# Clean-up of names, unused semaphores and a repeated constant, with a one-step shift in the interleaved second layernorm of the attention phase

A Trainium2 kernel in raw Bass, reviewed for correctness before it was run.

## The reference

~~~python
import numpy as np
import jax
import jax.numpy as jnp
def _softmax(x, axis=-1):
    return jax.nn.softmax(x, axis=axis)
def _gelu(x):
    return jax.nn.gelu(x, approximate=True)
def _silu(x):
    return jax.nn.silu(x)
def _sigmoid(x):
    return jax.nn.sigmoid(x)
def _layernorm(x, axis=-1, eps=1e-05):
    m = jnp.mean(x, axis=axis, keepdims=True)
    v = jnp.var(x, axis=axis, keepdims=True)
    return (x - m) / jnp.sqrt(v + eps)
def _scatter_add(tgt, idx, src, axis=0):
    return tgt.at[idx].add(src)
def _segment_sum(src, seg, n):
    return jax.ops.segment_sum(src, seg, n)
kernel_name = 'mk_seq_preln_d1_jaxref_r4_dba53b'
def setup_inputs(seed: int=0):
    np.random.seed(seed)
    _w = jnp.asarray
    def _L0_attn_setup():
        import jax, jax.numpy as jnp
        import numpy as np
        H = 256
        NH = 16
        HD = H // NH
        def rotate_half(x):
            x1, x2 = jnp.split(x, 2, axis=-1)
            return jnp.concatenate((-x2, x1), axis=-1)
        def apply_rope(q, k, cos, sin):
            q = q.astype(jnp.bfloat16)
            k = k.astype(jnp.bfloat16)
            cos = cos.astype(jnp.bfloat16)[None, None]
            sin = sin.astype(jnp.bfloat16)[None, None]
            n_prefix = q.shape[-2] - cos.shape[-2]
            q_pre, q_pat = jnp.split(q, [n_prefix], axis=-2)
            k_pre, k_pat = jnp.split(k, [n_prefix], axis=-2)
            q_pat = q_pat * cos + rotate_half(q_pat) * sin
            k_pat = k_pat * cos + rotate_half(k_pat) * sin
            q = jnp.concatenate([q_pre, q_pat], axis=-2).astype(jnp.float32)
            k = jnp.concatenate([k_pre, k_pat], axis=-2).astype(jnp.float32)
            return (q, k)
        key = jax.random.key(seed)
        ks = jax.random.split(key, 12)
        B, T, P = (16, 1029, 256)
        s = 1.0 / np.sqrt(H)
        return {'hidden_states': jax.random.normal(ks[0], (B, T, H), dtype=jnp.float32), 'cos': jax.random.uniform(ks[1], (P, HD), dtype=jnp.float32, minval=-1.0, maxval=1.0), 'sin': jax.random.uniform(ks[2], (P, HD), dtype=jnp.float32, minval=-1.0, maxval=1.0), 'wq': jax.random.normal(ks[3], (H, H), dtype=jnp.float32) * s, 'bq': jax.random.normal(ks[4], (H,), dtype=jnp.float32) * 0.01, 'wk': jax.random.normal(ks[5], (H, H), dtype=jnp.float32) * s, 'wv': jax.random.normal(ks[6], (H, H), dtype=jnp.float32) * s, 'bv': jax.random.normal(ks[7], (H,), dtype=jnp.float32) * 0.01, 'wo': jax.random.normal(ks[8], (H, H), dtype=jnp.float32) * s, 'bo': jax.random.normal(ks[9], (H,), dtype=jnp.float32) * 0.01}
    _L0_attn_in = _L0_attn_setup()
    def _L0_ffn_setup():
        import jax, jax.numpy as jnp
        import numpy as np
        B, S, D = (4, 1024, 256)
        E, F_EXP = (16, 512)
        F_C = 2.0
        F_SH = 512
        key = jax.random.key(seed)
        ks = jax.random.split(key, 8)
        s = 0.02
        return {'hidden_states': jax.random.normal(ks[0], (B, S, D), jnp.float32), 'gate_w': jax.random.normal(ks[1], (E, D), jnp.float32) * s, 'Wg': jax.random.normal(ks[2], (E, F_EXP, D), jnp.float32) * s, 'Wu': jax.random.normal(ks[3], (E, F_EXP, D), jnp.float32) * s, 'Wd': jax.random.normal(ks[4], (E, D, F_EXP), jnp.float32) * s, 'Ws_g': jax.random.normal(ks[5], (F_SH, D), jnp.float32) * s, 'Ws_u': jax.random.normal(ks[6], (F_SH, D), jnp.float32) * s, 'Ws_d': jax.random.normal(ks[7], (D, F_SH), jnp.float32) * s}
    _L0_ffn_in = _L0_ffn_setup()
    _d = {'L0_attn_hidden_states': _L0_attn_in['hidden_states'], 'L0_attn_cos': _L0_attn_in['cos'], 'L0_attn_sin': _L0_attn_in['sin'], 'L0_attn_wq': _L0_attn_in['wq'], 'L0_attn_bq': _L0_attn_in['bq'], 'L0_attn_wk': _L0_attn_in['wk'], 'L0_attn_wv': _L0_attn_in['wv'], 'L0_attn_bv': _L0_attn_in['bv'], 'L0_attn_wo': _L0_attn_in['wo'], 'L0_attn_bo': _L0_attn_in['bo'], 'L0_ffn_gate_w': _L0_ffn_in['gate_w'], 'L0_ffn_Wg': _L0_ffn_in['Wg'], 'L0_ffn_Wu': _L0_ffn_in['Wu'], 'L0_ffn_Wd': _L0_ffn_in['Wd'], 'L0_ffn_Ws_g': _L0_ffn_in['Ws_g'], 'L0_ffn_Ws_u': _L0_ffn_in['Ws_u'], 'L0_ffn_Ws_d': _L0_ffn_in['Ws_d']}
    _x0 = _d['L0_attn_hidden_states']
    _d['L0_attn_hidden_states'] = jax.random.normal(jax.random.fold_in(jax.random.key(seed), 1), (8, 1024, 256), dtype=_x0.dtype)
    del _x0
    return _d
def reference(L0_attn_hidden_states, L0_attn_cos, L0_attn_sin, L0_attn_wq, L0_attn_bq, L0_attn_wk, L0_attn_wv, L0_attn_bv, L0_attn_wo, L0_attn_bo, L0_ffn_gate_w, L0_ffn_Wg, L0_ffn_Wu, L0_ffn_Wd, L0_ffn_Ws_g, L0_ffn_Ws_u, L0_ffn_Ws_d):
    def _L0_attn_ref(hidden_states, cos, sin, wq, bq, wk, wv, bv, wo, bo):
        import jax, jax.numpy as jnp
        import numpy as np
        H = 256
        NH = 16
        HD = H // NH
        def rotate_half(x):
            x1, x2 = jnp.split(x, 2, axis=-1)
            return jnp.concatenate((-x2, x1), axis=-1)
        def apply_rope(q, k, cos, sin):
            q = q.astype(jnp.bfloat16)
            k = k.astype(jnp.bfloat16)
            cos = cos.astype(jnp.bfloat16)[None, None]
            sin = sin.astype(jnp.bfloat16)[None, None]
            n_prefix = q.shape[-2] - cos.shape[-2]
            q_pre, q_pat = jnp.split(q, [n_prefix], axis=-2)
            k_pre, k_pat = jnp.split(k, [n_prefix], axis=-2)
            q_pat = q_pat * cos + rotate_half(q_pat) * sin
            k_pat = k_pat * cos + rotate_half(k_pat) * sin
            q = jnp.concatenate([q_pre, q_pat], axis=-2).astype(jnp.float32)
            k = jnp.concatenate([k_pre, k_pat], axis=-2).astype(jnp.float32)
            return (q, k)
        B, T, _ = hidden_states.shape
        q = (hidden_states @ wq + bq).reshape(B, T, NH, HD).transpose(0, 2, 1, 3)
        k = (hidden_states @ wk).reshape(B, T, NH, HD).transpose(0, 2, 1, 3)
        v = (hidden_states @ wv + bv).reshape(B, T, NH, HD).transpose(0, 2, 1, 3)
        q, k = apply_rope(q, k, cos, sin)
        scale = 1.0 / jnp.sqrt(jnp.float32(HD))
        scores = jnp.einsum('bhqd,bhkd->bhqk', q, k) * scale
        attn = jax.nn.softmax(scores, axis=-1)
        out = jnp.einsum('bhqk,bhkd->bhqd', attn, v)
        out = out.transpose(0, 2, 1, 3).reshape(B, T, H)
        return out @ wo + bo
    def _L0_ffn_ref(hidden_states, gate_w, Wg, Wu, Wd, Ws_g, Ws_u, Ws_d):
        import jax, jax.numpy as jnp
        import numpy as np
        B, S, D = (4, 1024, 256)
        E, F_EXP = (16, 512)
        F_C = 2.0
        F_SH = 512
        b, s, d = hidden_states.shape
        e = gate_w.shape[0]
        cap = int(s * F_C / e)
        logits = jnp.einsum('bsd,ed->bse', hidden_states, gate_w)
        scores = jax.nn.softmax(logits, axis=-1).transpose(0, 2, 1)
        topk_w, topk_idx = jax.lax.top_k(scores, cap)
        x_tok = jnp.take_along_axis(hidden_states[:, None, :, :], topk_idx[..., None], axis=2)
        g = jnp.einsum('becd,efd->becf', x_tok, Wg)
        u = jnp.einsum('becd,efd->becf', x_tok, Wu)
        h = jax.nn.gelu(g, approximate=False) * u
        eo = jnp.einsum('becf,edf->becd', h, Wd) * topk_w[..., None]
        offs = (jnp.arange(b) * s)[:, None, None]
        flat_idx = (topk_idx + offs).reshape(-1)
        flat = jnp.zeros((b * s, d), hidden_states.dtype)
        flat = flat.at[flat_idx].add(eo.reshape(-1, d))
        out = flat.reshape(b, s, d)
        gs = jnp.einsum('bsd,fd->bsf', hidden_states, Ws_g)
        us = jnp.einsum('bsd,fd->bsf', hidden_states, Ws_u)
        shared = jnp.einsum('bsf,df->bsd', jax.nn.gelu(gs, approximate=False) * us, Ws_d)
        return out + shared
    x = L0_attn_hidden_states
    x = x + _L0_attn_ref(_layernorm(x, axis=-1), L0_attn_cos, L0_attn_sin, L0_attn_wq, L0_attn_bq, L0_attn_wk, L0_attn_wv, L0_attn_bv, L0_attn_wo, L0_attn_bo)
    x = x + _L0_ffn_ref(_layernorm(x, axis=-1), L0_ffn_gate_w, L0_ffn_Wg, L0_ffn_Wu, L0_ffn_Wd, L0_ffn_Ws_g, L0_ffn_Ws_u, L0_ffn_Ws_d)
    return x
_drawn_inputs = setup_inputs
def setup_inputs(seed=0):
    import zlib
    import numpy as np
    out = dict(_drawn_inputs(seed))
    spreads = {}
    factors = {'L0_attn_bq': 32.985,
     'L0_attn_bv': 5.825,
     'L0_attn_bo': 5.496,
     'L0_ffn_gate_w': 8.0,
     'L0_ffn_Wg': 8.0,
     'L0_ffn_Wu': 8.0,
     'L0_ffn_Wd': 8.0,
     'L0_ffn_Ws_g': 8.0,
     'L0_ffn_Ws_u': 8.0,
     'L0_ffn_Ws_d': 8.0}
    for name, (base, spread) in spreads.items():
        noise = np.random.default_rng([zlib.crc32(name.encode()), seed]).standard_normal(out[name].shape)
        drawn = base * np.exp(spread * noise) if base else spread * noise
        out[name] = jnp.asarray(drawn.astype(out[name].dtype))
    for name, factor in factors.items():
        out[name] = (out[name] * factor).astype(out[name].dtype)
    return out
~~~

## The kernel before

This version passed the check below.

Parts that the change does not touch are left out, as marked.

~~~python
import concourse.bass as bass
from concourse import mybir
from contextlib import ExitStack
F32 = mybir.dt.float32
BF16 = mybir.dt.bfloat16
FR = mybir.dt.float32r
I32 = mybir.dt.int32
U32 = mybir.dt.uint32
ALU = mybir.AluOpType
ACT = mybir.ActivationFunctionType
AX = mybir.AxisListType
P = 128
QUAD = 32
EPS = 1e-5
NEWTON_STEPS = 3
RSQRT_MAGIC = float(0x5F3759DF)
D, F, E = 256, 512, 16
class Tally:
    def __init__(self, sem, base=0):
        self.sem, self.base, self.n = sem, base, 0
    def inc(self, instruction):
        instruction.then_inc(self.sem, 1)
# ... lines 23 to 38 left out
RSQRT_STEPS = 3 + 3 * NEWTON_STEPS
# ... lines 40 to 45 left out
def attention(nc, d, ident, SC, B):
    H, NH, HD = 256, 16, 16
    T = 1024
    TT = T // P
    G = NH // 4
    KH = H // P
    NQ = T // 512
    STEPS = NQ * TT
    ROPE_TILES = 2
    SC_TILES = 4 * TT
    HALF = SC_TILES // NQ
    LEAD = 8
    ST_BANKS = 3
    P_STEPS = 2
    def scores(grp, a, z):
        return [("sc", grp, n % HALF // (TT // NQ), n // HALF * (TT // NQ) + n % (TT // NQ)) for n in range(a, z)]
    def last_score(grp, qh):
        return ("sc", grp, 3, TT // NQ * (qh + 1) - 1)
    def slot_items(g, prev, more):
        t = g + 1
        base = (scores(g, HALF + LEAD, SC_TILES) + scores(t, 0, 3) + [("nm", g, 1)] + scores(t, 3, HALF + 4)
                + [("nm", t, 0)] + scores(t, HALF + 4, HALF + LEAD))
        steps = [[] for _ in range(STEPS)]
        for n, item in enumerate(base):
            steps[n * STEPS // len(base)].append(item)
        extra = {3: [("ot", g - 1, 1)], 11: [("ot", g, 0)]}
        more_items = [{1: [("qkT", 2)], 4: [("aot", 0, 1)], 5: [("aot", 1, 1)], 10: [("proj", 0)], 12: [("proj", 1)]},
                      {0: [("qkT", 3)], 2: [("xt", 0, 1)], 4: [("xt", 1, 1)], 9: [("qk", 0, 1)], 12: [("qk", 1, 1)], 14: [("qk", 2, 1)]},
                      {0: [("qk", 3, 1)], 8: [("qkT", G)], 9: [("x2t", 0)], 13: [("x2t", 1)]},
                      {1: [("qkT", G + 1)], 5: [("lg", 0)], 6: [("lg", 1)]}][g]
        for s, items in more_items.items():
            extra[s] = extra.get(s, []) + items
        for s, items in extra.items():
            steps[s] = items + steps[s]
        def kept(i):
            if not more and (i[0] in ("xt", "qk") or (i[0] in ("sc", "nm", "qkT") and i[1] >= G)):
                return False
            return prev or not (i[0] in ("aot", "proj", "x2t", "lg") or i[:2] == ("ot", -1))
        return [[i for i in st if kept(i)] for st in steps]
    PRO = ([("xt", 0, 0), ("xt", 1, 0)] + [("qk", n, 0) for n in (3, 0, 1, 2)] + [("qkT", 0), ("qkT", 1), ("v", 0), ("v", 1)]
           + scores(0, 0, HALF + 4) + [("nm", 0, 0)] + scores(0, HALF + 4, HALF + LEAD))
    TAIL = [("ot", -1, 1), ("aot", 0, 0), ("aot", 1, 0), ("proj", 0), ("proj", 1), ("x2t", 0), ("x2t", 1), ("lg", 0), ("lg", 1)]
    def split_late(item):
        return item[0] in ("xt", "aot") and item[2] == 1
    def by_scalar(item):
        return split_late(item) or item[0] == "x2t"
    KINDS = {"all": lambda item: True, "vector": lambda item: not by_scalar(item), "scalar": by_scalar,
             "split": split_late}
    class Turn:
        def __init__(self, b, prev=False, more=False):
            self.kind = b if isinstance(b, str) else "turn"
            self.slots = [slot_items(g, prev, more) for g in range(G)] if self.kind == "turn" else []
            self.flush = [("v", 0), ("v", 1)] if more else []
            self.order = {"prologue": PRO, "tail": TAIL,
# ... lines 100 to 129 left out
    with ctx:
        def sb(name, shape, dt):
            return ctx.enter_context(nc.sbuf_tensor("sb_" + name, shape, dt))
        def sem(name):
            return ctx.enter_context(nc.semaphore(name))
        identb = sb("identb", [P, P], BF16)
        WH = sb("WH", [P, KH, 4 * H], FR)
        WL = sb("WL", [P, KH, 4 * H], FR)
# ... lines 138 to 144 left out
        XA = sb("XA", [P, TT, H], F32)
        XR = sb("XR", [P, TT, H], F32)
        XN = sb("XN", [P, TT, H], F32)
        XN2 = sb("XN2", [P, TT, H], F32)
        XH = sb("XH", [P, KH, T], FR)
        XL = sb("XL", [P, KH, T], FR)
        XT = sb("XT", [P, KH, T], F32)
        AH = sb("AH", [P, KH, T], FR)
        AL = sb("AL", [P, KH, T], FR)
        QP = sb("QP", [P, TT, NH, QUAD], BF16)
        KP = sb("KP", [P, TT, NH, QUAD], BF16)
        QS = sb("QS", [P, T], BF16)
        KT = [sb(f"KT{g}", [P, T], BF16) for g in range(G)]
        QM = [[sb(f"QM{g}{j}", [P, T], BF16) for j in range(4)] for g in range(G)]
        VA = sb("VA", [P, TT, NH, QUAD], F32)
        PR = [sb(f"PR{n}", [P, 4, 512], F32) for n in range(P_STEPS)]
        OT = sb("OT", [P, 512], F32)
        AO = sb("AO", [P, TT, H], F32)
        W_raw = AO[:].rearrange("p a c -> p (a c)").rearrange("p (k n) -> p k n", k=KH)
        NS = sb("NS", [12, T], BF16)
        MX = sb("MX", [P, 2, 4, TT], F32)
        NM = sb("NM", [P, TT, 4, 3], BF16)
        nmr = sb("nmr", [P, 4, TT], F32)
        RD = sb("RD", [P, 2, 4, 4], F32)
        stats = sb("stats", [P, TT, 6], F32)
        mv = [sb(f"mv{n}", [P, TT, 2], F32) for n in range(2)]
        rstd = [sb(f"rstd{n}", [P, TT], F32) for n in range(2)]
        nt1 = sb("nt1", [P, TT], F32)
        nt2 = sb("nt2", [P, TT], F32)
        shifted = sb("shifted", [P, TT, E], F32)
        powers = sb("powers", [P, TT, E], F32)
        top = sb("top", [P, TT], F32)
        total = sb("total", [P, TT], F32)
        rt1 = sb("rt1", [P, ROPE_TILES, NH, HD], BF16)
        rt2 = sb("rt2", [P, ROPE_TILES, NH, HD], BF16)
        credit = sb("credit", [P, 2], F32)
        dve_scratch = sb("dve_scratch", [P, 1], F32)
        pool_scratch = sb("pool_scratch", [P, 2], F32)
        ring = [ctx.enter_context(nc.psum_tensor(f"ring{i}", [P, 2, 512], F32)) for i in range(2)]
        st_bank = [ctx.enter_context(nc.psum_tensor(f"st{i}", [P, 512], F32)) for i in range(ST_BANKS)]
        pv_bank = ctx.enter_context(nc.psum_tensor("pv", [P, 512], F32))
        ident_in = sem("ident_in")
        const_in = sem("const_in")
        w_in = sem("w_in")
        xa_in = sem("xa_in")
        xr_in = sem("xr_in")
        x1_out = sem("x1_out")
        xn2_ready = [sem(f"xn2_ready{h}") for h in range(2)]
        xn2_out = sem("xn2_out")
        wh_ready = sem("wh_ready")
        wl_ready = sem("wl_ready")
        high_ready = sem("high_ready")
        split_ready = sem("split_ready")
        shifted_ready = sem("shifted_ready")
        powers_ready = sem("powers_ready")
        const_ready = sem("const_ready")
        fills = sem("fills")
        bias_added = sem("bias_added")
        xn_ready = [sem(f"xn_ready{h}") for h in range(2)]
        rstd_ready = [sem(f"rstd_ready{n}") for n in range(2)]
        ring_full = sem("ring_full")
        vector_freed = sem("vector_freed")
        scalar_freed = sem("scalar_freed")
        rope_done = sem("rope_done")
        qm_in = sem("qm_in")
        nm_ready = sem("nm_ready")
        nm_in = sem("nm_in")
        st_full = sem("st_full")
        st_free = sem("st_free")
        pv_done = sem("pv_done")
        ot_ready = sem("ot_ready")
        dve_own = sem("dve_own")
        pool_own = sem("pool_own")
        N_CONST = 6
        block = ctx.enter_context(nc.Block())
        @block.sync
        def _(sp):
            def rows(name, b):
                return d[name][bass.ds(b * T, T), :].rearrange("(i p) h -> p i h", p=P)
            sp.dma_start(XA[:], rows("x", 0)).then_inc(xa_in, 16)
            sp.dma_start(ident[:], d["ident"]).then_inc(ident_in, 16)
            for n, name in enumerate(("wq", "wk", "wv", "wo")):
                sp.dma_start(W_raw[:, :, H * n:H * n + H], d[name].rearrange("(k p) n -> p k n", p=P)).then_inc(w_in, 16)
# ... lines 228 to 251 left out
            def store_xn2(b):
                for h in range(2):
                    sp.wait_ge(xn2_ready[h], b + 1)
                sp.dma_start(rows("xn2", b), XN2[:]).then_inc(xn2_out, 16)
            def turn(b, prev, more):
                t = Turn(b, prev, more)
                if more:
# ... lines 259 to 277 left out
            turns(sp, turn)
            sp.wait_ge(vector_freed, Turn("tail").vector_done(("proj", 1)))
            store_x1(B - 1)
            store_xn2(B - 1)
# ... lines 282 to 285 left out
        def _(pool):
# ... lines 287 to 290 left out
            own.inc(nc.gpsimd.memset(VA[:], 0.0))
            own.wait(pool)
            nc.gpsimd.memset(VA[:, :, :, HD:HD + 1], 1.0).then_inc(fills, 1)
            def settle(column=0):
                nc.gpsimd.tensor_tensor(pool_scratch[:, column:column + 1], ident[:, 0:1], ident[:, 0:1], ALU.mult)
            def add_bias(b):
                pool.wait_ge(xr_in, 16 * (b + 1))
                nc.gpsimd.tensor_tensor(XR[:], XR[:], b_o[:].unsqueeze(1).to_broadcast([P, TT, H]),
                                        ALU.add).then_inc(bias_added, 1)
            def rope(b, own, after):
                pool.wait_ge(vector_freed, after)
                for n, A in enumerate((QP, KP)):
                    if n:
                        pool.wait_ge(rope_done, 2 * b + 1)
                    a = A[:, TT - ROPE_TILES:TT, :, 0:HD]
                    h = HD // 2
# ... lines 307 to 310 left out
                    own.inc(nc.gpsimd.tensor_tensor(rt2[:, :, :, h:HD], a[:, :, :, 0:h], over(sinb, h, HD), ALU.mult))
                    own.wait(pool)
                    nc.gpsimd.tensor_tensor(a, rt1[:], rt2[:], ALU.add).then_inc(rope_done, 1)
            ROPE_INCS = 2
            def negated_maxima(grp, qh, own, after):
                pool.wait_ge(vector_freed, after)
                settle()
                c = slice(TT // NQ * qh, TT // NQ * (qh + 1))
# ... lines 319 to 321 left out
                for n in range(2):
                    own.wait(pool)
                    settle()
                    own.inc(nc.gpsimd.tensor_copy(part[n], rest))
                    own.wait(pool)
                    own.inc(nc.gpsimd.tensor_tensor(rest, rest, part[n], ALU.subtract))
                own.wait(pool)
                settle()
                nc.gpsimd.tensor_copy(part[2], rest).then_inc(nm_ready, 1)
            NM_INCS = 5
            def split(t, item, own):
                hi, lo = (XH, XL) if item[0] == "xt" else (AH, AL)
                c = slice(512 * item[1], 512 * item[1] + 512)
                pool.wait_ge(scalar_freed, t.upto(item, "scalar"))
                settle(1)
                own.inc(nc.gpsimd.tensor_copy(hi[:, :, c], XT[:, :, c]))
                own.wait(pool)
                nc.gpsimd.tensor_tensor(lo[:, :, c], XT[:, :, c], hi[:, :, c].bitcast(F32),
                                        ALU.subtract).then_inc(split_ready, 1)
            SPLIT_INCS = 1
            def normalise(n, count, out, src, ready, own):
                pool.wait_ge(rstd_ready[n], count)
                for h in range(2):
                    i = slice(TT // 2 * h, TT // 2 * (h + 1))
                    shape = [P, TT // 2, H]
                    own.inc(nc.gpsimd.tensor_tensor(out[:, i, :], src[:, i, :], mv[n][:, i, 0:1].to_broadcast(shape),
                                                    ALU.subtract))
                    own.wait(pool)
                    nc.gpsimd.tensor_tensor(out[:, i, :], out[:, i, :], rstd[n][:, i].unsqueeze(2).to_broadcast(shape),
                                            ALU.mult).then_inc(ready[h], 1)
            NORMALISE_INCS = 2
            pool.wait_ge(ident_in, 16)
            pool.wait_ge(const_in, 16 * N_CONST)
            pool.wait_ge(const_ready, 1)
            pro = Turn("prologue")
            rope(0, own, pro.vector_done(("qk", 3, 0)))
            negated_maxima(0, 0, own, pro.vector_done(last_score(0, 0)))
            HEAD = own.n
            PER_FIRST = ROPE_INCS + NQ * G * NM_INCS + 2 * SPLIT_INCS + NORMALISE_INCS
            PER = PER_FIRST + 2 * SPLIT_INCS + NORMALISE_INCS
            assert HEAD == 1 + ROPE_INCS + NM_INCS
            def turn(b, prev, more):
                t = Turn(b, prev, more)
                own = Tally(pool_own, HEAD + (PER_FIRST + (b - 1) * PER if prev else 0))
# ... lines 366 to 382 left out
        def _(dve):
# ... lines 384 to 422 left out
            LN_INCS = 2 * TT + RSQRT_STEPS - 1
            GATE_INCS = 3 + 2
            OT_INCS = 1
            def consume(item, t, b, own):
                dve.wait_ge(ring_full, t.upto(item))
                R = ring[t.pair(item)]
                kind = item[0]
                if kind in ("xt", "aot"):
                    hi, lo = (XH, XL) if kind == "xt" else (AH, AL)
                    c = slice(512 * item[1], 512 * item[1] + 512)
                    dve.wait_ge(high_ready, item[1] + 1 + (2 if kind == "aot" else 0))
                    out = nc.vector.tensor_tensor(lo[:, :, c], R[:], hi[:, :, c].bitcast(F32), ALU.subtract)
                elif kind == "qk":
# ... lines 436 to 491 left out
            dve.wait_ge(ident_in, 16)
            nc.vector.tensor_copy(identb[:], ident[:])
            dve.wait_ge(const_in, 16 * N_CONST)
            nc.vector.tensor_copy(cosb[:], cs_in[:, 0])
# ... lines 496 to 498 left out
                                    ALU.mult).then_inc(const_ready, 1)
            for item in PRO:
                consume(item, Turn("prologue"), 0, own)
            HEAD = own.n
            PER_FIRST = LN_INCS + (2 * G - 1) * OT_INCS
            PER = PER_FIRST + LN_INCS + GATE_INCS + OT_INCS
            def turn(b, prev, more):
                t = Turn(b, prev, more)
                own = Tally(dve_own, HEAD + (PER_FIRST + (b - 1) * PER if prev else 0))
                norm_steps = [0, 0]
                for g in range(G):
                    for s in range(STEPS):
                        for item in t.slots[g][s]:
                            if not by_scalar(item):
                                consume(item, t, b, own)
                            for n, wanted, start in ((0, more, 7), (1, prev, STEPS + 6)):
                                k = norm_steps[n]
                                if wanted and g * STEPS + s >= start and k < RSQRT_STEPS:
                                    if k < RSQRT_STEPS - 1:
                                        own.inc(rstd_step(n, k, own))
                                    else:
                                        rstd_step(n, k, own).then_inc(rstd_ready[n], 1)
                                    norm_steps[n] += 1
                        if more and g == 0:
                            if s == 1:
                                own.wait(dve)
                                dve.wait_ge(xa_in, 16 * (b + 2))
                                settle()
                            if s in (1, 3, 5, 6):
                                n = (1, 3, 5, 6).index(s)
                                statistics(0, XA, (2 * n, 2 * n + 1), own)
                        if prev and g == 1:
                            if s == 1:
                                x1_stands(t.vector_done(("proj", 1)), own)
                            if s in (1, 2, 3, 4):
                                statistics(1, XR, (2 * (s - 1), 2 * (s - 1) + 1), own)
                        if prev and (g, s) == (3, 9):
                            finish_gates(b - 1, own)
                for item in t.flush:
# ... lines 538 to 545 left out
            for half in range(2):
                consume(("proj", half), tail, B, own)
                x1_stands(tail.vector_done(("proj", half)), own)
                statistics(1, XR, range(TT // 2 * half, TT // 2 * (half + 1)), own)
            own.wait(dve)
            dve.wait_ge(xn2_out, 16 * (B - 1))
            settle()
            normalise(1, XN2, XR, xn2_ready, own)
            for item in TAIL[5:]:
                if not by_scalar(item):
                    consume(item, tail, B, own)
            finish_gates(B - 1, own)
        @block.scalar
        def _(act):
            act.wait_ge(w_in, 64)
            nc.scalar.copy(WH[:], W_raw[:]).then_inc(wh_ready, 1)
            act.wait_ge(ident_in, 16)
            nc.scalar.activation(credit[:, 0:1], ident[:, 0:1], ACT.Exp).then_inc(st_free, ST_BANKS)
            nc.scalar.activation(credit[:, 1:2], ident[:, 0:1], ACT.Exp).then_inc(ot_ready, 1)
            def evacuate(b, half):
                act.wait_ge(pv_done, G * STEPS * b + TT * (half + 1) + P_STEPS)
                nc.scalar.copy(OT[:], pv_bank[:]).then_inc(ot_ready, 1)
            def high_parts(item, t):
                act.wait_ge(ring_full, t.upto(item))
                hi = XH if item[0] == "xt" else AH
                nc.scalar.copy(hi[:, :, 512 * item[1]:512 * item[1] + 512], ring[t.pair(item)][:]).then_inc(high_ready, 1)
            def empty(item, t):
                splits = t.upto(item, "split") - (2 if split_late(item) else 0)
                if not (isinstance(splits, int) and splits <= 0):
                    act.wait_ge(split_ready, splits)
                act.wait_ge(ring_full, t.upto(item))
                nc.scalar.copy(XT[:, :, 512 * item[1]:512 * item[1] + 512], ring[t.pair(item)][:]).then_inc(scalar_freed, 1)
            def gate_powers(b, after):
                act.wait_ge(vector_freed, after)
                nc.scalar.activation(powers[:], shifted[:], ACT.Exp).then_inc(powers_ready, 1)
            for item in PRO[:2]:
                high_parts(item, Turn("prologue"))
            def turn(b, prev, more):
                t = Turn(b, prev, more)
                for g in range(G):
                    for s in range(STEPS):
                        step = g * STEPS + s
                        items = t.slots[g][s]
                        cut = (len(items) + 1) // 2
                        for j in range(4):
                            n = 4 * step + j
                            if j == 0:
                                act.wait_ge(pv_done, G * STEPS * b + step + 1)
                            act.wait_ge(st_full, 4 * G * STEPS * b + n + 1)
                            nc.scalar.activation(PR[step % P_STEPS][:, j, :], st_bank[n % ST_BANKS][:], ACT.Exp,
                                                 scale=0.25).then_inc(st_free, 1)
                            if j == 0 and s % TT == 1 and (prev or step > 1):
                                half = step // TT - 1
                                if half == -1:
                                    act.wait_ge(ring_full, t.before())
                                elif half == 0:
                                    act.wait_ge(ring_full, t.upto(("ot", -1, 1)) if prev else t.before())
                                else:
                                    act.wait_ge(ring_full, t.upto(("ot", (half - 1) // 2, (half - 1) % 2)))
# ... lines 605 to 621 left out
        def _(pe):
            pe.wait_ge(ident_in, 16)
            def fill(item, t, b):
# ... lines 625 to 631 left out
                R = ring[t.pair(item)]
# ... lines 633 to 639 left out
                elif kind == "qk":
                    if item == ("qk", 3, 0):
                        pe.wait_ge(wl_ready, 1)
                        pe.wait_ge(vector_freed, t.vector_done(("xt", 1, 0)))
                    elif item == ("qk", 0, 1):
                        pe.wait_ge(split_ready, t.upto(("xt", 1, 1), "split"))
                    for m in range(2):
                        i = 2 * item[1] + m
# ... lines 648 to 657 left out
                elif kind == "qkT":
                    g = item[1] % G
                    if t.kind == "prologue":
                        pe.wait_ge(vector_freed, t.vector_done(("qk", 2, 0)))
                        pe.wait_ge(const_ready, 1)
                    pe.wait_ge(rope_done, 2 * (b + item[1] // G + 1))
# ... lines 664 to 681 left out
                elif kind == "ot":
                    _, g, qh = item
                    pe.wait_ge(ot_ready, 2 * G * b + 2 * g + qh + 2)
                    for m in range(4):
                        out = nc.tensor.transpose(R[:, 0, P * m:P * m + P], OT[:, P * m:P * m + P], ident[:])
# ... lines 687 to 692 left out
                elif kind == "proj":
                    if t.kind == "tail":
                        pe.wait_ge(vector_freed, t.vector_done(("aot", item[1], 0)))
                    else:
                        pe.wait_ge(split_ready, t.upto(("aot", item[1], 1), "split"))
                    for m in range(4):
                        i = 4 * item[1] + m
# ... lines 700 to 709 left out
                elif kind == "lg":
                    pe.wait_ge(scalar_freed, t.upto(("x2t", item[1]), "scalar"))
                    for m in range(4):
                        i = 4 * item[1] + m
# ... lines 714 to 720 left out
            def score_bank(b, g, s, j):
                n = 4 * (g * STEPS + s) + j
                back = {0: 0, 1: -2, 2: -1}.get(n, n - 2)
                pe.wait_ge(st_free, 4 * G * STEPS * b + ST_BANKS + back)
                qh, kt = s // TT, s % TT
                nc.tensor.matmul(st_bank[n % ST_BANKS][:], KT[g][:, P * kt:P * kt + P],
                                 QM[g][j][:, 512 * qh:512 * qh + 512], start=True, stop=True).then_inc(st_full, 1)
            def weigh_values(t, b, g, s):
                step = g * STEPS + s
                kt = s % TT
                if kt == 0:
                    pe.wait_ge(ot_ready, 2 * G * b + step // TT + 1)
                    if step == 0:
                        pe.wait_ge(vector_freed, t.before("vector"))
                pe.wait_ge(st_free, 4 * G * STEPS * b + 4 * (step + 1) + ST_BANKS)
                for j in range(4):
                    out = nc.tensor.matmul(pv_bank[QUAD * j:QUAD * j + QUAD, :], VA[:, kt, 4 * g + j, :],
                                           PR[step % P_STEPS][:, j, :], start=(kt == 0), stop=(kt == TT - 1))
                return out
            def finish_step(t, b, step):
                weigh_values(t, b, step // STEPS, step % STEPS).then_inc(pv_done, 1)
            def turn(b, prev, more):
                t = Turn(b, prev, more)
                for g in range(G):
                    for s in range(STEPS):
# ... lines 746 to 754 left out
                        if g or s:
                            finish_step(t, b, g * STEPS + s - 1)
                        for item in items[cut:]:
                            fill(item, t, b)
                finish_step(t, b, G * STEPS - 1)
                for item in t.flush:
                    fill(item, t, b)
            turns(pe, turn)
            for item in TAIL:
                fill(item, Turn("tail"), B)
KD, KF = D // P, F // P
CAP = 128
def feed_forward(nc, d, ident, SC, WT, IX, W, WH, WL, shared_out, B, shared):
    T = 1024
    TT = T // P
    BE = B * E
    CT = 4 if shared else B // 2
    N = CT * P
    HALVES = 2
    K = HALVES if shared else 2 * HALVES
    R = B if shared else E // 2
    ROUNDS = CAP // 8
    tag = "sh_" if shared else "ex_"
    ctx = ExitStack()
    with ctx:
        def sb(name, shape, dt):
            return ctx.enter_context(nc.sbuf_tensor(tag + name, shape, dt))
        def sem(name):
            return ctx.enter_context(nc.semaphore(tag + name))
        XG = [sb(f"XG{c}", [P, CT, D], F32) for c in range(2)]
        XH = [sb(f"XH{c}", [P, KD, N], FR) for c in range(2)]
        XL = [sb(f"XL{c}", [P, KD, N], FR) for c in range(2)]
        GL = [sb(f"GL{c}", [P, N], F32) for c in range(2)]
        HF = [sb(f"HF{c}", [P, N], F32) for c in range(2)]
        HH = [sb(f"HH{c}", [P, KF, N], FR) for c in range(2)]
        HL = [sb(f"HL{c}", [P, KF, N], FR) for c in range(2)]
        YS = [sb(f"YS{c}", [P, CT, D], F32) for c in range(2)]
        if shared:
# ... lines 793 to 801 left out
        else:
            rows_in = sb("rows_in", [P, B], U32)
            rows_out = sb("rows_out", [P, B], U32)
            WC = [sb(f"WC{q}", [P, B], F32) for q in range(2)]
            pool_scratch = sb("pool_scratch", [P, 1], F32)
        gu = [ctx.enter_context(nc.psum_tensor(f"{tag}gu{i}", [P, 2, 512], F32)) for i in range(2)]
        turned = ctx.enter_context(nc.psum_tensor(f"{tag}turned", [P, KD, 512], F32))
        y = ctx.enter_context(nc.psum_tensor(f"{tag}y", [P, 2, 512], F32))
# ... lines 810 to 819 left out
        gelu_ready = sem("gelu_ready")
        hf_ready = sem("hf_ready")
        hh_ready = sem("hh_ready")
        hl_ready = sem("hl_ready")
        y_full = sem("y_full")
        ys_ready = sem("ys_ready")
        y_out = shared_out if shared else [sem(f"y_out{c}") for c in range(2)]
        ic_ready = sem("ic_ready")
        oc_ready = sem("oc_ready")
        wc_ready = sem("wc_ready")
        settled = sem("settled")
        sct_full = sem("sct_full")
        sct_ready = sem("sct_ready")
        sel_ready = sem("sel_ready")
        sel_full = sem("sel_full")
        sel_done = sem("sel_done")
        own_sem = sem("own")
        block = ctx.enter_context(nc.Block())
        def groups(engine, body):
            body(0, True, R == 1)
            if R > 2:
                with engine.Fori(1, R - 1) as r:
                    body(r, False, False)
            if R > 1:
                body(R - 1, False, True)
        Y_INC = CT if not shared else 1
        X_INC = 16 if shared else 16 * CT
        def expert(r, k):
            return 2 * r + k // HALVES
        def weights_at(e):
            if e is None:
# ... lines 851 to 908 left out
        def _(pool):
            if shared:
                return
            def settle(own):
                if not isinstance(own.base, int) or own.base + own.n > 0:
                    own.wait(pool)
                own.inc(nc.gpsimd.tensor_tensor(pool_scratch[:], ident[:, 0:1], ident[:, 0:1], ALU.mult))
            def take_rows(IC, e, own, taken):
                settle(own)
                nc.gpsimd.tensor_copy(IC[:], IX[:, :, bass.ds(e, 1)].rearrange("p b a -> p (b a)")
                                      ).then_inc(taken, 1)
                pool.wait_ge(taken, e + 1)
            def gather(r, k, own):
                n = r * K + k
                if k % HALVES == 0:
                    if not (isinstance(n, int) and n == 0):
                        for c in range(2):
                            pool.wait_ge(x_in[c], X_INC * expert(r, k))
                    take_rows(rows_in, expert(r, k), own, ic_ready)
                if not (isinstance(n, int) and n < 2):
                    pool.wait_ge(turned_full, n - 1)
                settle(own)
                for t in range(CT):
                    b = CT * (k % HALVES) + t
                    nc.gpsimd.indirect_dma_start(
                        out=XG[k % 2][:, t, :], out_offset=None, in_=d["xn2"],
                        in_offset=bass.IndirectOffsetOnAxis(ap=rows_in[:, b:b + 1], axis=0)).then_inc(x_in[k % 2], 16)
            def scatter(r, k, own):
                n = r * K + k
                e = expert(r, k)
                if k % HALVES == 0:
                    if not (isinstance(n, int) and n == 0):
                        for c in range(2):
                            pool.wait_ge(y_out[c], 16 * CT * e)
                    take_rows(rows_out, e, own, oc_ready)
                if isinstance(n, int) and n == 0:
                    for c in range(2):
                        pool.wait_ge(shared_out[c], 16 * B * 1024 // (4 * P) // 2)
                pool.wait_ge(ys_ready, Y_INC * (n + 1))
                if not (isinstance(e, int) and e == 0):
                    pool.wait_ge(y_out[k % 2], 16 * CT * e)
                settle(own)
                for t in range(CT):
                    b = CT * (k % HALVES) + t
                    nc.gpsimd.indirect_dma_start(
                        out=d["out"], out_offset=bass.IndirectOffsetOnAxis(ap=rows_out[:, b:b + 1], axis=0),
                        in_=YS[k % 2][:, t, :], in_offset=None, compute_op=ALU.add).then_inc(y_out[k % 2], 16)
            own = Tally(settled)
            gather(0, 0, own)
            gather(0, 1, own)
            HEAD = own.n
            PER = 2 * K + 2 * (K // HALVES)
            def group(r, first, last):
                own = Tally(settled, HEAD if first else HEAD + r * PER - 1)
                for k in range(K):
                    if not (last and k >= K - 2):
                        gather(r if k < K - 2 else r + 1, (k + 2) % K, own)
                    if not (first and k == 0):
                        scatter(r if k else r - 1, (k - 1) % K, own)
            groups(pool, group)
            own = Tally(settled, HEAD + R * PER - 1 - 3)
            scatter(R - 1, K - 1, own)
            for c in range(2):
                pool.wait_ge(y_out[c], 16 * CT * R * K // 2)
        @block.scalar
        def _(act):
# ... lines 975 to 1022 left out
        def _(dve):
# ... lines 1024 to 1027 left out
            def take_scores(e, q):
                if not (isinstance(e, int) and e < 2):
                    dve.wait_ge(ys_ready, Y_INC * HALVES * (e - 1))
                nc.vector.tensor_copy(WC[q][:], WT[:, :, bass.ds(e, 1)].rearrange("p b a -> p (b a)")
                                      ).then_inc(wc_ready, 1)
# ... lines 1033 to 1039 left out
                if not (isinstance(i, int) and i < 2):
                    dve.wait_ge(hl_ready, i - 1)
                dve.wait_ge(gelu_ready, i + 1)
                nc.vector.tensor_tensor(HF[f % 2][:], GL[f % 2][:], gu[f % 2][:, 1, 0:N], ALU.mult).then_inc(hf_ready, 1)
            def low(n, k, f):
                dve.wait_ge(hh_ready, KF * n + f + 1)
                nc.vector.tensor_tensor(HL[k % 2][:, f, :], HF[f % 2][:], HH[k % 2][:, f, :].bitcast(F32),
                                        ALU.subtract).then_inc(hl_ready, 1)
            def result(r, k):
                n = r * K + k
                dve.wait_ge(y_full, n + 1)
                if not (isinstance(n, int) and n < 2):
                    dve.wait_ge(y_out[k % 2], X_INC * (r * (K // 2) + k // 2))
                if not shared and isinstance(n, int) and n < 2:
                    for c in range(2):
                        dve.wait_ge(shared_out[c], 16 * B * 1024 // (4 * P) // 2)
                yv = y[:].rearrange("p a (c n) -> p (a c) n", n=D)
                if shared:
                    dve.wait_ge(x1_in[k % 2], 16 * (r * (K // 2) + k // 2 + 1))
                    nc.vector.tensor_tensor(YS[k % 2][:], yv, X1[k % 2][:], ALU.add).then_inc(ys_ready, 1)
                else:
                    dve.wait_ge(wc_ready, expert(r, k) + 1)
                    for t in range(CT):
                        b = CT * (k % HALVES) + t
                        nc.vector.tensor_scalar(YS[k % 2][:, t, :], yv[:, t, :], WC[(k // HALVES) % 2][:, b:b + 1],
                                                None, ALU.mult).then_inc(ys_ready, 1)
            CHUNKS = R * K
            TURNS = -(-ROUNDS // CHUNKS)
            def select(s, part, own):
                own.wait(dve)
                if part == 0:
# ... lines 1071 to 1139 left out
        def _(pe):
# ... lines 1141 to 1202 left out
            if shared:
                pe.wait_ge(sel_ready, 1)
                nc.tensor.transpose(turned[:, 0, 0:BE], vals[:], ident[0:BE, 0:BE])
                nc.tensor.transpose(turned[:, 1, 0:BE], indf[:], ident[0:BE, 0:BE]).then_inc(sel_full, 1)
            down(R - 1, K - 1)
def program(nc, d, B):
    with ExitStack() as ctx:
        SC = ctx.enter_context(nc.sbuf_tensor("gate_scores", [P, 1024 // P, B * E], F32))
        WT = ctx.enter_context(nc.sbuf_tensor("taken_scores", [P, B, E], F32))
        IX = ctx.enter_context(nc.sbuf_tensor("taken_rows", [P, B, E], U32))
        ident = ctx.enter_context(nc.sbuf_tensor("identity", [P, P], F32))
        attention(nc, d, ident, SC, B)
        shapes = [[P, KD, F], [P, KD, F], [P, KF, D]]
        W = [ctx.enter_context(nc.sbuf_tensor(f"weights{i}", shape, F32)) for i, shape in enumerate(shapes)]
        WH, WL = [[[ctx.enter_context(nc.sbuf_tensor(f"weights_{part}{q}{i}", shape, FR)) for i, shape in enumerate(shapes)]
                   for q in range(2)] for part in ("high", "low")]
        shared_out = [ctx.enter_context(nc.semaphore(f"shared_out{c}")) for c in range(2)]
        feed_forward(nc, d, ident, SC, WT, IX, W, WH, WL, shared_out, B, True)
        feed_forward(nc, d, ident, SC, WT, IX, W, WH, WL, shared_out, B, False)
def kernel(**inputs):
# ... lines 1223 to 1226 left out
    B, T, H = a["hidden_states"].shape
# ... lines 1228 to 1239 left out
    d = {n: nc.dram_tensor(n, v.shape, mybir.dt.from_np(v.dtype), kind="ExternalInput").ap() for n, v in arrays.items()}
    d["xn2"] = nc.dram_tensor("xn2", (B * T, H), F32, kind="Internal").ap()
    d["out"] = nc.dram_tensor("out", (B * T, H), F32, kind="ExternalOutput").ap()
# ... lines 1243 to 1246 left out
~~~

## The change

The edit tidies the kernel. It gives the scalar engine's scratch tile and the table of extra slot items clearer names, drops two semaphores that nothing uses any more, and names the count of shared-result stores once as `SHARED_STORES`. It also lets VectorE start the reciprocal square root of the second layernorm one step earlier, in the step right after its last statistics. The normalised rows can then reach the gather of later work slightly sooner.

~~~diff
--- before.py
+++ after.py
@@ -68,13 +68,13 @@
         steps = [[] for _ in range(STEPS)]
         for n, item in enumerate(base):
             steps[n * STEPS // len(base)].append(item)
         extra = {3: [("ot", g - 1, 1)], 11: [("ot", g, 0)]}
-        more_items = [{1: [("qkT", 2)], 4: [("aot", 0, 1)], 5: [("aot", 1, 1)], 10: [("proj", 0)], 12: [("proj", 1)]},
-                      {0: [("qkT", 3)], 2: [("xt", 0, 1)], 4: [("xt", 1, 1)], 9: [("qk", 0, 1)], 12: [("qk", 1, 1)], 14: [("qk", 2, 1)]},
-                      {0: [("qk", 3, 1)], 8: [("qkT", G)], 9: [("x2t", 0)], 13: [("x2t", 1)]},
-                      {1: [("qkT", G + 1)], 5: [("lg", 0)], 6: [("lg", 1)]}][g]
-        for s, items in more_items.items():
+        extras = [{1: [("qkT", 2)], 4: [("aot", 0, 1)], 5: [("aot", 1, 1)], 10: [("proj", 0)], 12: [("proj", 1)]},
+                  {0: [("qkT", 3)], 2: [("xt", 0, 1)], 4: [("xt", 1, 1)], 9: [("qk", 0, 1)], 12: [("qk", 1, 1)], 14: [("qk", 2, 1)]},
+                  {0: [("qk", 3, 1)], 8: [("qkT", G)], 9: [("x2t", 0)], 13: [("x2t", 1)]},
+                  {1: [("qkT", G + 1)], 5: [("lg", 0)], 6: [("lg", 1)]}][g]
+        for s, items in extras.items():
             extra[s] = extra.get(s, []) + items
         for s, items in extra.items():
             steps[s] = items + steps[s]
         def kept(i):
@@ -176,9 +176,9 @@
         top = sb("top", [P, TT], F32)
         total = sb("total", [P, TT], F32)
         rt1 = sb("rt1", [P, ROPE_TILES, NH, HD], BF16)
         rt2 = sb("rt2", [P, ROPE_TILES, NH, HD], BF16)
-        credit = sb("credit", [P, 2], F32)
+        act_scratch = sb("act_scratch", [P, 2], F32)
         dve_scratch = sb("dve_scratch", [P, 1], F32)
         pool_scratch = sb("pool_scratch", [P, 2], F32)
         ring = [ctx.enter_context(nc.psum_tensor(f"ring{i}", [P, 2, 512], F32)) for i in range(2)]
         st_bank = [ctx.enter_context(nc.psum_tensor(f"st{i}", [P, 512], F32)) for i in range(ST_BANKS)]
@@ -194,9 +194,8 @@
         wh_ready = sem("wh_ready")
         wl_ready = sem("wl_ready")
         high_ready = sem("high_ready")
         split_ready = sem("split_ready")
-        shifted_ready = sem("shifted_ready")
         powers_ready = sem("powers_ready")
         const_ready = sem("const_ready")
         fills = sem("fills")
         bias_added = sem("bias_added")
@@ -510,9 +509,9 @@
                     for s in range(STEPS):
                         for item in t.slots[g][s]:
                             if not by_scalar(item):
                                 consume(item, t, b, own)
-                            for n, wanted, start in ((0, more, 7), (1, prev, STEPS + 6)):
+                            for n, wanted, start in ((0, more, 7), (1, prev, STEPS + 5)):
                                 k = norm_steps[n]
                                 if wanted and g * STEPS + s >= start and k < RSQRT_STEPS:
                                     if k < RSQRT_STEPS - 1:
                                         own.inc(rstd_step(n, k, own))
@@ -559,10 +558,10 @@
         def _(act):
             act.wait_ge(w_in, 64)
             nc.scalar.copy(WH[:], W_raw[:]).then_inc(wh_ready, 1)
             act.wait_ge(ident_in, 16)
-            nc.scalar.activation(credit[:, 0:1], ident[:, 0:1], ACT.Exp).then_inc(st_free, ST_BANKS)
-            nc.scalar.activation(credit[:, 1:2], ident[:, 0:1], ACT.Exp).then_inc(ot_ready, 1)
+            nc.scalar.activation(act_scratch[:, 0:1], ident[:, 0:1], ACT.Exp).then_inc(st_free, ST_BANKS)
+            nc.scalar.activation(act_scratch[:, 1:2], ident[:, 0:1], ACT.Exp).then_inc(ot_ready, 1)
             def evacuate(b, half):
                 act.wait_ge(pv_done, G * STEPS * b + TT * (half + 1) + P_STEPS)
                 nc.scalar.copy(OT[:], pv_bank[:]).then_inc(ot_ready, 1)
             def high_parts(item, t):
@@ -773,8 +772,9 @@
     HALVES = 2
     K = HALVES if shared else 2 * HALVES
     R = B if shared else E // 2
     ROUNDS = CAP // 8
+    SHARED_STORES = 16 * B * HALVES // 2
     tag = "sh_" if shared else "ex_"
     ctx = ExitStack()
     with ctx:
         def sb(name, shape, dt):
@@ -831,9 +831,8 @@
         sct_full = sem("sct_full")
         sct_ready = sem("sct_ready")
         sel_ready = sem("sel_ready")
         sel_full = sem("sel_full")
-        sel_done = sem("sel_done")
         own_sem = sem("own")
         block = ctx.enter_context(nc.Block())
         def groups(engine, body):
             body(0, True, R == 1)
@@ -942,9 +941,9 @@
                             pool.wait_ge(y_out[c], 16 * CT * e)
                     take_rows(rows_out, e, own, oc_ready)
                 if isinstance(n, int) and n == 0:
                     for c in range(2):
-                        pool.wait_ge(shared_out[c], 16 * B * 1024 // (4 * P) // 2)
+                        pool.wait_ge(shared_out[c], SHARED_STORES)
                 pool.wait_ge(ys_ready, Y_INC * (n + 1))
                 if not (isinstance(e, int) and e == 0):
                     pool.wait_ge(y_out[k % 2], 16 * CT * e)
                 settle(own)
@@ -1051,9 +1050,9 @@
                 if not (isinstance(n, int) and n < 2):
                     dve.wait_ge(y_out[k % 2], X_INC * (r * (K // 2) + k // 2))
                 if not shared and isinstance(n, int) and n < 2:
                     for c in range(2):
-                        dve.wait_ge(shared_out[c], 16 * B * 1024 // (4 * P) // 2)
+                        dve.wait_ge(shared_out[c], SHARED_STORES)
                 yv = y[:].rearrange("p a (c n) -> p (a c) n", n=D)
                 if shared:
                     dve.wait_ge(x1_in[k % 2], 16 * (r * (K // 2) + k // 2 + 1))
                     nc.vector.tensor_tensor(YS[k % 2][:], yv, X1[k % 2][:], ALU.add).then_inc(ys_ready, 1)
~~~

## The check

The check is the build for the chip, then a run in the instruction-level simulator with its race detector on. The run must end, and the outputs must be finite and agree with the reference within bounds. The ways it can end:

A. it passes
B. a data race: two accesses to the same memory (SBUF, PSUM or DRAM) that nothing orders, a PSUM bank conflict among them
C. a semaphore race: a wait that different increments can meet, or an increment or clear that is not ordered with a wait and can change what the wait sees
D. deadlock or hang: instructions wait on each other for ever, whether the build finds the cycle, the simulator stops, or the run times out
E. NaN or inf turns up in an output or on the way
F. wrong values: finite, but they differ from the reference by more than the check allows
G. a read of memory that was never written or still holds another tile's data, or an access out of bounds
H. the build refuses the kernel: no space, an operand or instruction that the hardware rules do not allow, or a check of the builder such as low-precision accumulation
I. the chip stops the program with an error

## The review, before the run

Only one edit moves an instruction: the start of the second norm's Newton steps, from `STEPS + 6` to `STEPS + 5`. The others are renames, removals and a constant.

**Statistics before rsqrt.** `STEPS` is NQ*TT = 16, so the chain now starts at slot step 21, which is g = 1, s = 5. `statistics(1, XR, (2 * (s - 1), 2 * (s - 1) + 1), own)` runs at s = 1 to 4 and covers tiles 0 to 7. It stands after the item loop of its step, so tiles 6 and 7 are issued at the end of s = 4. The first `rstd_step(1, 0, own)` follows the first item of s = 5, so every tile of `mv[1]` has been issued. A start of `STEPS + 4` would have been wrong, and 5 is the earliest correct one. The first norm already has this spacing: last statistics at s = 6, start at 7. The same `rstd_step` function therefore already works one step after its statistics, including its wait on the bn results.

**Shared `nt1`, `nt2`.** Both norms use these scratch tiles, so the chains must not interleave. `base` has 8+3+1+17+1+4 = 34 items. From step 7 of g = 0 the base items number 2, 3, 2, 2, 2 for steps 7 to 11, plus `("ot", 0, 0)` at step 11. That makes 12 = `RSQRT_STEPS`. The first chain ends by step 11 even without `prev`, ten steps before the second begins.

**The second chain completes.** At g = 1 the items from s = 5 number 2, 2, 2, 3, 2, 2, so it ends at s = 10 when `more` is false. With `("qk", 0, 1)` at s = 9 it ends at s = 9. All 12 steps run in both forms, so `LN_INCS`, `PER_FIRST` and `PER` still match the real increments and the `Tally` bases of later trips hold. `own.wait` covers only earlier increments of the same queue, so moving the chain one step earlier cannot create a cycle.

**`rstd[1]`, `mv[1]` against GpSimd.** The pool reads both in `normalise` after `pool.wait_ge(rstd_ready[n], count)`. Still exactly one increment arrives per turn with `prev`, from the last step. The write-after-read on the previous batch must already be ordered before the `mv[1]` writes at s = 1. Pool's last read of `rstd[1]` is in the instruction that increments `ready[h]`, so an ordering through that increment protects both tiles. The two items between the old and new starts are ordinary score items, which are unlikely to carry it.

**XN2, x2t, lg.** They wait on counts that did not change. An earlier `rstd_ready[1]` only lets the pool start sooner, and timing was never its guard.

**SHARED_STORES.** Old: 16·B·1024 // 512 // 2 = 16·B. New: 16·B·2 // 2 = 16·B. With B = 8 both are 128. `HALVES` is 2 in both modes, so the expert phase, where K is 4, still waits for the shared phase's count.

**Removed semaphores.** `gate_powers` waits on `vector_freed`, not `shifted_ready`, and then increments `powers_ready`. The selection transposes use `sel_ready` and `sel_full`. No visible line uses `shifted_ready` or `sel_done`. A use in an omitted line would be a NameError at build.

**Renames.** `extras` is read by the loop below it. It is distinct from `extra`, and `kept` uses the parameter `more`. `act_scratch` replaces `credit` in both visible places with the same shape and columns.

**Numerics.** Arithmetic is unchanged and no tile's shape or dtype changes.

**Least trust.** The new start step deserves it, since the body of `rstd_step` is not shown. The first norm's identical spacing closes most of that doubt.

Chances: A 94%, B 2%, C 0.5%, D 0.5%, E 0.3%, F 1%, G 0.2%, H 1.3%, I 0.2%.

Forecast: A

## The result

The version passed the check.

## Which parts matter

Each of these was run through the same check:

- the change without its part at lines 946 to 1055 (from `pool.wait_ge(shared_out[c], 16 * B * 1024 // (4 * P) // 2)`) of the kernel before: passed the check

## Why

The full version passed. The version with the two `SHARED_STORES` waits put back to the old expression passed too. What follows is how the visible code accounts for that.

**Start of the second norm.** `STEPS` is 16, so `STEPS + 5` is step 21, which is g = 1, s = 5. `statistics(1, XR, (2 * (s - 1), 2 * (s - 1) + 1), own)` runs at s = 1 to 4, after the item loop of its step. Tiles 6 and 7 are therefore issued at the end of s = 4. The first `rstd_step` is issued in s = 5, after that step's first item has been consumed. All eight tiles of `mv[1]` stand earlier in the same VectorE stream.

With `STEPS + 4`, the chain would begin inside the item loop of s = 4, before the statistics of tiles 6 and 7. If the first Newton step reads `mv[1]` for all tiles, as the data flow suggests, those two would get a reciprocal square root from whatever `mv[1]` held before (not run).

**Shared scratch.** `mv` and `rstd` are declared once per norm but `nt1` and `nt2` only once, so the two norms appear to share them and their chains must not overlap. The first starts at step 7. When `prev` is false, steps 7 to 11 hold 2, 3, 2, 2 and 3 items, which is exactly the 12 `RSQRT_STEPS`. With `prev`, without which there is no second chain in the turn, `("proj", 0)` adds an item at step 10; the first chain still ends at step 11, and the second begins at step 21. A first chain that ran past step 20 would mix the two (not run).

**Counts.** `LN_INCS` is 2·8 + 12 − 1 = 27 and did not change. From s = 5 of g = 1 the items number 2, 2, 2, 3, 2, 2 without `more`, so the twelfth Newton step falls on the first item of s = 10. With `("qk", 0, 1)` at s = 9 it falls in s = 9. Every step is still issued within the turn, and the `Tally` bases built from `PER_FIRST` and `PER` stay true. `rstd_ready[1]` still gets one increment per turn with `prev`. A start so late that the turn ran out of items would have dropped that increment, for which GpSimd waits at `pool.wait_ge(rstd_ready[n], count)` (not run).

**Reuse of `mv[1]` and `rstd[1]`.** GpSimd reads both in `normalise`. VectorE consumes `lg` at g = 3 of the same turn. The visible links are `dve.wait_ge(ring_full, t.upto(item))`, PE's `pe.wait_ge(scalar_freed, t.upto(("x2t", item[1]), "scalar"))` and ScalarE's `act.wait_ge(ring_full, t.upto(item))` in `empty`. If PE's fill of `x2t` waits for `xn2_ready`, as the data flow requires, VectorE has seen the pool finish long before g = 1 of the next turn. A shift of one step lies far inside that margin. The link through `xn2_ready` is in lines left out.

**`SHARED_STORES`.** Both expressions give 16·B, which is 128 for B = 8. The shared phase makes R·K = 16 chunks, eight stores per buffer at 16 each, so 128 is what each semaphore reaches. The run with this part undone supports the equality. With `K` in place of `HALVES`, the expert phase would compute 256, because its `K` is 4, and wait for ever on a semaphore that stops at 128 (not run).

**Names and semaphores.** The build succeeded, so no left-out line that ran during the build uses `shifted_ready`, `sel_done` or `credit`.

The runs do not settle whether the earlier start saves any time, nor what `rstd_step` waits on inside its body. No run isolates the moved step.

## On a chip

The Trainium skill's VectorE page says that the pipeline drain does not make a same-engine read-after-write safe on silicon. The moved Newton steps therefore rest on whatever waits `rstd_step` makes through the `own` it is given. Its body is left out; the simulator's race detector accepted the kernel. No run on a chip is shown, and neither is any timing of the earlier start.

## The review in hindsight

The forecast was right. The step that decided it was "5 is the earliest correct one". The review placed the last statistics at the end of s = 4, after the item loop, and the new start inside s = 5. It then counted items per step to show that the two chains do not share `nt1` and `nt2` at once, and that all twelve steps still run. The equality 16·B on both sides also stands, and the run with that part undone agrees.

The statement "The two items between the old and new starts are ordinary score items" holds as well. Each `rstd_step` follows an item, so the first one moves from behind index 13 of `base` to behind index 11, and indices 12 and 13 are both scores. Index 11 is `("nm", g, 1)`, which VectorE consumes before the chain at either start.

The same paragraph of the review closes the reuse of `mv[1]` only by saying that it "must already be ordered". The visible `lg` and `x2t` waits give most of a concrete chain from the pool back to VectorE, and the review did not follow it.

## What to carry to other kernels

When a start step in an interleaved schedule moves, place its producer exactly: note whether the producer stands before or after the item loop of its step, and find the earliest start that still follows it. Check also that a wait orders the producer's write before the read, because issue order on one engine does not make it safe on silicon, and that readers on other engines have finished with the old contents. Then count the items to the end of the turn, so that every increment is still issued and chains sharing scratch stay apart. When a repeated wait value becomes a named constant, evaluate it in every mode of the function, because a parameter such as `K` may differ between the phase that counts and the phase that waits.
